# Moving the degree normalisation and the chunk-key preparation from the start of a message pass into the static tail steps of the group pipeline, with small reorderings at the pass start

A Trainium2 kernel in raw Bass, reviewed for correctness before it was run.

## The reference

~~~python
import numpy as np
import jax
import jax.numpy as jnp
def _softmax(x, axis=-1):
    return jax.nn.softmax(x, axis=axis)
def _gelu(x):
    return jax.nn.gelu(x, approximate=True)
def _silu(x):
    return jax.nn.silu(x)
def _sigmoid(x):
    return jax.nn.sigmoid(x)
def _layernorm(x, axis=-1, eps=1e-05):
    m = jnp.mean(x, axis=axis, keepdims=True)
    v = jnp.var(x, axis=axis, keepdims=True)
    return (x - m) / jnp.sqrt(v + eps)
def _scatter_add(tgt, idx, src, axis=0):
    return tgt.at[idx].add(src)
def _segment_sum(src, seg, n):
    return jax.ops.segment_sum(src, seg, n)
kernel_name = 'mk_gnn_resnorm_d2_gnn_r32_5f3256'
def setup_inputs(seed: int=0):
    np.random.seed(seed)
    _w = jnp.asarray
    def _rec_inputs():
        import jax
        import jax.numpy as jnp
        _gk = jax.random.key(seed)
        x = -0.0003713 + 1 * jax.random.normal(jax.random.fold_in(_gk, 1), (3125, 128), jnp.float32)
        _s = jax.random.randint(jax.random.fold_in(_gk, 2), (50000,), 0, 3125, jnp.int32)
        _d = jax.random.randint(jax.random.fold_in(_gk, 3), (50000,), 0, 3125, jnp.int32)
        _loop = jnp.arange(3125, dtype=jnp.int32)
        src = jnp.concatenate([_s, _d, _loop])
        dst = jnp.concatenate([_d, _s, _loop])
        _o = jnp.argsort(dst, stable=True)
        src = src[_o]
        dst = dst[_o]
        edge_attr_32 = 0.000312547 + 1.00004 * jax.random.normal(jax.random.fold_in(_gk, 11), (103125, 32), jnp.float32)
        edge_weight = jax.random.uniform(jax.random.fold_in(_gk, 13), (103125,), jnp.float32, 0.0, 1)
        return (x, src, dst, edge_attr_32, edge_weight)
    x, src, dst, edge_attr_32, edge_weight = _rec_inputs()
    def _L0_gnn_setup():
        import jax, jax.numpy as jnp
        import numpy as np
        N = 3125
        E = 15625
        C_IN = 128
        C_OUT = 128
        C_EDGE = 32
        MESSAGE_STEPS = 2
        def _xavier(key, fan_in, fan_out):
            limit = float(np.sqrt(6.0 / (fan_in + fan_out)))
            return jax.random.uniform(key, (fan_in, fan_out), jnp.float32, -limit, limit)
        key = jax.random.key(seed)
        k = jax.random.split(key, 6)
        x = jax.random.normal(k[0], (N, C_IN), jnp.float32)
        edge_index = jax.random.randint(k[1], (2, E), 0, N, jnp.int64)
        edge_attr = jax.random.normal(k[2], (E, C_EDGE), jnp.float32)
        We1 = _xavier(k[3], 2 * C_IN + C_EDGE, C_OUT)
        be1 = jnp.zeros((C_OUT,), jnp.float32)
        We2 = _xavier(k[4], C_OUT, C_OUT)
        be2 = jnp.zeros((C_OUT,), jnp.float32)
        bias = jnp.zeros((C_OUT,), jnp.float32)
        return {'x': x, 'edge_index': edge_index, 'edge_attr': edge_attr, 'We1': We1, 'be1': be1, 'We2': We2, 'be2': be2, 'bias': bias}
    _L0_gnn_all = _L0_gnn_setup()
    _L0_gnn_in = {k: v for k, v in _L0_gnn_all.items() if k in ('We1', 'be1', 'We2', 'be2', 'bias')}
    del _L0_gnn_all
    def _L1_gnn_setup():
        import jax, jax.numpy as jnp
        import numpy as np
        N_NODES = 3125
        N_EDGES = 100000
        D = 128
        def gcn_conv(x, weight, bias, edge_index, edge_weight):
            n = x.shape[0]
            src, dst = (edge_index[0], edge_index[1])
            loop = jnp.arange(n, dtype=src.dtype)
            src = jnp.concatenate([src, loop])
            dst = jnp.concatenate([dst, loop])
            ew = jnp.concatenate([edge_weight, jnp.ones((n,), dtype=edge_weight.dtype)])
            deg = jax.ops.segment_sum(ew, dst, num_segments=n)
            dinv = jnp.where(deg > 0, jax.lax.rsqrt(jnp.where(deg > 0, deg, 1.0)), 0.0)
            norm = dinv[src] * ew * dinv[dst]
            h = x @ weight.T
            msg = h[src] * norm[:, None]
            out = jax.ops.segment_sum(msg, dst, num_segments=n)
            return out + bias
        key = jax.random.key(seed)
        k1, k2, k3, k4, k5 = jax.random.split(key, 5)
        x = jax.random.normal(k1, (N_NODES, D), dtype=jnp.float32)
        weight = jax.random.normal(k2, (D, D), dtype=jnp.float32) * (1.0 / np.sqrt(D))
        bias = jax.random.normal(k3, (D,), dtype=jnp.float32) * 0.01
        edge_weight = jax.random.uniform(k4, (N_EDGES,), dtype=jnp.float32)
        edge_index = jax.random.randint(k5, (2, N_EDGES), 0, N_NODES, dtype=jnp.int64 if jax.config.jax_enable_x64 else jnp.int32)
        return {'x': x, 'weight': weight, 'bias': bias, 'edge_weight': edge_weight, 'edge_index': edge_index}
    _L1_gnn_all = _L1_gnn_setup()
    _L1_gnn_in = {k: v for k, v in _L1_gnn_all.items() if k in ('weight', 'bias')}
    del _L1_gnn_all
    return {'x': x, 'src': src, 'dst': dst, 'edge_attr_32': edge_attr_32, 'edge_weight': edge_weight, 'L0_gnn_We1': _L0_gnn_in['We1'], 'L0_gnn_be1': _L0_gnn_in['be1'], 'L0_gnn_We2': _L0_gnn_in['We2'], 'L0_gnn_be2': _L0_gnn_in['be2'], 'L0_gnn_bias': _L0_gnn_in['bias'], 'L1_gnn_weight': _L1_gnn_in['weight'], 'L1_gnn_bias': _L1_gnn_in['bias']}
def reference(x, src, dst, edge_attr_32, edge_weight, L0_gnn_We1, L0_gnn_be1, L0_gnn_We2, L0_gnn_be2, L0_gnn_bias, L1_gnn_weight, L1_gnn_bias):
    import jax
    import jax.numpy as jnp
    def _L0_gnn_ref(x, edge_index, edge_attr, We1, be1, We2, be2, bias):
        import jax, jax.numpy as jnp
        import numpy as np
        N = 3125
        E = 15625
        C_IN = 128
        C_OUT = 128
        C_EDGE = 32
        MESSAGE_STEPS = 2
        def _xavier(key, fan_in, fan_out):
            limit = float(np.sqrt(6.0 / (fan_in + fan_out)))
            return jax.random.uniform(key, (fan_in, fan_out), jnp.float32, -limit, limit)
        ei = edge_index[0]
        ej = edge_index[1]
        h = x
        for _ in range(MESSAGE_STEPS):
            h_i = h[ei]
            h_j = h[ej]
            edge_input = jnp.concatenate([h_i, h_j, edge_attr], axis=-1)
            m_ij = jax.nn.relu(edge_input @ We1 + be1) @ We2 + be2
            m = jax.ops.segment_sum(m_ij, ej, num_segments=N)
            h = h + m
        return h + bias
    def _L1_gnn_ref(x, weight, bias, edge_weight, edge_index):
        import jax, jax.numpy as jnp
        import numpy as np
        N_NODES = 3125
        N_EDGES = 100000
        D = 128
        def gcn_conv(x, weight, bias, edge_index, edge_weight):
            n = x.shape[0]
            src, dst = (edge_index[0], edge_index[1])
            loop = jnp.arange(n, dtype=src.dtype)
            src = jnp.concatenate([src, loop])
            dst = jnp.concatenate([dst, loop])
            ew = jnp.concatenate([edge_weight, jnp.ones((n,), dtype=edge_weight.dtype)])
            deg = jax.ops.segment_sum(ew, dst, num_segments=n)
            dinv = jnp.where(deg > 0, jax.lax.rsqrt(jnp.where(deg > 0, deg, 1.0)), 0.0)
            norm = dinv[src] * ew * dinv[dst]
            h = x @ weight.T
            msg = h[src] * norm[:, None]
            out = jax.ops.segment_sum(msg, dst, num_segments=n)
            return out + bias
        h = gcn_conv(x, weight, bias, edge_index, edge_weight)
        h = jax.nn.relu(h)
        h = h + x
        return h
    edge_index = jnp.stack([src, dst])
    x = _layernorm(x + _L0_gnn_ref(x, edge_index, edge_attr_32, L0_gnn_We1, L0_gnn_be1, L0_gnn_We2, L0_gnn_be2, L0_gnn_bias), axis=-1)
    x = _layernorm(x + _L1_gnn_ref(x, L1_gnn_weight, L1_gnn_bias, edge_weight, edge_index), axis=-1)
    return x
_drawn_inputs = setup_inputs
def setup_inputs(seed=0):
    import zlib
    import numpy as np
    out = dict(_drawn_inputs(seed))
    spreads = {'L0_gnn_be1': (0.0, 0.1), 'L0_gnn_be2': (0.0, 0.1), 'L0_gnn_bias': (0.0, 2.0)}
    factors = {'edge_weight': 21.334, 'L1_gnn_bias': 8.0}
    for name, (base, spread) in spreads.items():
        noise = np.random.default_rng([zlib.crc32(name.encode()), seed]).standard_normal(out[name].shape)
        drawn = base * np.exp(spread * noise) if base else spread * noise
        out[name] = jnp.asarray(drawn.astype(out[name].dtype))
    for name, factor in factors.items():
        out[name] = (out[name] * factor).astype(out[name].dtype)
    return out
~~~

## The kernel before

This version passed the check below.

Parts that the change does not touch are left out, as marked.

~~~python
import concourse.bass as bass
from concourse import mybir
from contextlib import ExitStack
P = 128
NODES = 3125
EDGES = 103125
CE = 32
TILES = 26
NPAD = TILES * P
CH = 8
HALF = CH // 2
GE = CH * P
NG = -(-EDGES // GE)
PAIRS = (NG - 1) // 2
W = 64
CW = 8
HI = -(-NODES // P)
MID = HI * P // 2
BATCHES = (NG - 5) // 4
OWN_AT = CH - 1
PARTS4 = [(0, 6), (6, 6), (12, 6), (18, 7)]
KEYS = HI * CW
NWIN = -(-NODES // W)
OFF = 8191
BLK = 2 * P
NBLK = NPAD // BLK
EPS = 1e-5
TURN = "EPPEPEP" * 2
SIZE = {"E": 2, "P": 1}
def groups_in(items):
    return sum(SIZE[kind] for kind in items)
TG = groups_in(TURN)
TURNS = NG // TG
E_TURN, P_TURN = TURN.count("E"), TURN.count("P")
E_LAST = E_TURN * TURNS
P_LAST = P_TURN * TURNS
E_LAG, P_LAG = 3, 2
QUADS = [(q, min(4, TILES - q)) for q in range(0, TILES, 4)]
PIECES = [(t, min(7, TILES - t)) for t in range(0, TILES, 7)]
OUT_ACT = [t for t in range(1, 20, 2)]
OUT_DVE = [t for t in range(TILES) if t not in OUT_ACT]
OUTS = [(0, 1), (1, 1), (2, 2)] + QUADS[1:]
FULL = NODES // P
REST = NODES - FULL * P
def build(nc, xT, src_g, src_em, src_row, dst_row, dst_em, w_em, eaT, We1, be1, We2, be2, bias0, W1T, bias1,
          out, p_dram, q_dram, z_dram, base_dram, span_dram, cbase_dram):
    f32, bf16, f16, i32 = mybir.dt.float32, mybir.dt.bfloat16, mybir.dt.float16, mybir.dt.int32
    ALU, ACT, AX = mybir.AluOpType, mybir.ActivationFunctionType, mybir.AxisListType
    ctx = ExitStack()
    with ctx:
        def sb(name, shape, dt=f32):
            return ctx.enter_context(nc.sbuf_tensor(name, shape, dt))
        def sem(name):
            return ctx.enter_context(nc.semaphore(name))
# ... lines 55 to 157 left out
        ps = ctx.enter_context(nc.psum_tensor("ps", [P, 8, 512], f32))
        def hot_bf(s):
            return hot[s][:, :, 1, :].bitcast(bf16)[:, :, 0:W]
        def ps_pre(s, h):
            return ps[:, 2 * s + h, :]
        def ps_agg(s):
            return ps[:, 4 + s, 0:W]
        def ps_cw(s):
            return ps[0:4, 4 + s, W:2 * W]
        ps_own = ps[:, 6, :]
        ps_ids = ps[:, 7, :].bitcast(f16)[:, 0:4 * P]
        const_in = sem("const_in")
        meta_in = sem("meta_in")
        grp_in = sem("grp_in")
        x_in = [sem(f"x_in{i}") for i in range(len(PIECES))]
        xs_in = sem("xs_in")
        wpq_in = sem("wpq_in")
        be1_in = sem("be1_in")
        base_out = sem("base_out")
        base_in = sem("base_in")
        pool_const = sem("pool_const")
        dve_const = sem("dve_const")
        bounds = sem("bounds")
        flag_ready = sem("flag_ready")
        rel_ready = sem("rel_ready")
# ... lines 183 to 278 left out
        USES = [PAIRS + 1, PAIRS]
        TAILS = [3 * USES[0] + 2, 3 * USES[1] + 2]
# ... lines 281 to 328 left out
        LAST_USE = 2 * (PAIRS + 1) + P_LAST // 2 + 1
        @block.sync
        def _(sp):
            sp.dma_start(dgrp, dst_row.rearrange("(g c p) -> g c p", c=CH, p=P)).then_inc(grp_in, 16)
            sp.dma_start(wpq[:, :, :], We1[0:2 * P, :].rearrange("(a f) n -> f a n", a=2)).then_inc(wpq_in, 16)
            for i in range(0, len(PIECES), 2):
                cols = slice(PIECES[i][0] * P, min(sum(PIECES[i]) * P, NODES))
                sp.dma_start(hT[:, cols], xT[:, cols]).then_inc(x_in[i], 16)
            sp.dma_start(be1_bc[:, :], be1.rearrange("(a n) -> a n", a=1).to_broadcast([P, P])).then_inc(be1_in, 16)
            sp.dma_start(dsts[:, :], dst_em).then_inc(meta_in, 16)
            sp.wait_ge(bounds, 10)
            sp.dma_start(base_dram.rearrange("(n a) -> n a", a=1), bint[:, :]).then_inc(base_out, 16)
            sp.dma_start(span_dram.rearrange("(n a) -> n a", a=2), spans[:, :]).then_inc(base_out, 16)
# ... lines 342 to 346 left out
            sp.dma_start(base_row[:, :], brow).then_inc(base_in, 16)
            sp.dma_start(base_bc[:, :], brow.to_broadcast([P, NG])).then_inc(base_in, 16)
            sp.dma_start(span_row[:, :], span_dram.rearrange("(a n) -> a n", a=1)).then_inc(base_in, 16)
            sp.dma_start(cbase, cbase_dram.rearrange("(a n) -> a n", a=1).to_broadcast([P, NG * CH])
# ... lines 351 to 356 left out
            for p in range(3):
# ... lines 358 to 377 left out
                with sp.If(fast == 1):
                    def load(g, s, k, j, q):
# ... lines 380 to 383 left out
                        row = dst_row[bass.ds(g * GE, GE)].rearrange("(a n) -> a n", a=1)
                        sp.dma_start(dbc[s][:, :], row.to_broadcast([W, GE])).then_inc(dbc_in[s], 16)
                        if old:
                            if first:
# ... lines 388 to 439 left out
        def _(pool):
# ... lines 441 to 450 left out
            pool.iota(row_id[:, :], pattern=[[P, HI]], base=-MID, channel_multiplier=1,
                      allow_small_or_imprecise_dtypes=True).then_inc(pool_const, 1)
            pool.memset(cw[:, :], 0.0).then_inc(pool_const, 1)
            pool.memset(aggT[:, :], 0.0).then_inc(pool_const, 1)
            pool.wait_ge(pool_const, 9)
# ... lines 456 to 509 left out
        def _(pe):
# ... lines 511 to 531 left out
            for p in range(3):
                if p < 2:
                    for a, copied, done in ((0, p_copied, p_mm), (1, q_copied, q_mm)):
                        for j in range(TILES // 2):
# ... lines 536 to 541 left out
                            for t in (2 * j, 2 * j + 1):
                                if a == 0 and p == 0 and t % PIECES[0][1] == 0:
                                    pe.wait_ge(x_in[t // PIECES[0][1]], 16)
                                mm = nc.tensor.matmul(ps[:, 4 * a + j % 4, (t % 2) * P:(t % 2 + 1) * P],
                                                      hT[:, t * P:(t + 1) * P], wpq[:, a, :], start=True, stop=True)
                            mm.then_inc(done, 1)
                    pe.wait_ge(p_copied, 13 * (p + 1))
                    pe.wait_ge(q_copied, 13 * (p + 1))
                if p == 0:
                    pe.wait_ge(flag_ready, 1)
                    fast = pe.value_load(flag[0:1, 0:1], min_val=0, max_val=1)
                    pe.wait_ge(const_in, 16 * 5)
                    pe.wait_ge(pool_const, 10)
                    pe.wait_ge(dve_const, 8)
                    for s in range(2):
                        pe.wait_ge(rhs_const[s], 16)
                if p == 1:
                    for t in range(TILES):
                        mm = nc.tensor.matmul(ps[:, 7, t:t + 1], cw[:, t * P:(t + 1) * P], parts[:, 0:1],
                                              start=True, stop=True)
                    mm.then_inc(deg_mm, 1)
                with pe.If(fast == 1):
                    def turn_ids(q):
                        for i in range(4):
                            col = own_ids[:, bass.ds(q * 4 + 3 + i, 1)].to_broadcast([P, P])
                            tr = nc.tensor.transpose(ps_ids[:, i * P:(i + 1) * P], col, ident16[:, :])
                        tr.then_inc(ids_turned, 1)
                    def own_part(j, q):
                        done = batch(p, q) * 4 + j
                        pe.wait_ge(shot_made, done + 1)
                        if j == 3 and not (type(q) is int and q == BATCHES - 1):
                            turn_ids(q + 1)
                        if j == 0:
# ... lines 575 to 580 left out
                        for t in range(t0, t0 + n):
                            for k in range(3):
                                mm = nc.tensor.matmul(ps_own, p_part[k][:, t, :],
                                                      shot[j % 2][:, t - t0, :, :].rearrange("p j e -> p (j e)"),
                                                      start=(t == 0 and k == 0), stop=(t == HI - 1 and k == 2))
                        mm.then_inc(own_mm, 1)
                    def products(g, s, k, j, q):
                        n = nth(p, g)
# ... lines 589 to 612 left out
                        sum_products(p, s, HALF, CH).then_inc(scat_mm, 1)
                    def step(g, s, k, j, q):
                        if q is not None:
                            own_part(j, q)
                        if type(g) is not int:
                            products(g + 1, 1 - s, k + s, (j + 1) % 4, q + 1 if j == 3 else q)
                        elif g < NG - 1:
                            products(g + 1, 1 - s, k + s, (g + 2) % 4, (g + 2) // 4)
                        sums(g, s)
                    def adjacency(q, m, first):
                        n = q * 2 + m
                        for b in range(CH // 2):
                            if b % 2 == 0:
                                pe.wait_ge(ehot_made, 2 * n + b // 2 + 1)
                            if not (first and m == 0):
                                pe.wait_ge(adj_copied, (n - 1) * (CH // 2) + b + 1)
                            for c in (2 * b, 2 * b + 1):
                                mm = nc.tensor.matmul(ps[:, b, (c % 2) * KEYS:(c % 2 + 1) * KEYS],
                                                      low[m][:, c, :], khot[m][:, c, :], start=True, stop=True)
                            mm.then_inc(adj_mm, 1)
                    def block_sums(q, slot, first):
                        pe.wait_ge(adj_copied, (q + 1) * CH)
                        if not first:
                            pe.wait_ge(part_copied, q)
                        for t in range(HI):
                            mm = nc.tensor.matmul(ps[:, 6, 0:P], blocks[slot][:, t, :], node_b[:, t, :],
                                                  start=(t == 0), stop=(t == HI - 1))
                        mm.then_inc(part_mm, 1)
                    def merge_sums(q, slot, added):
                        pe.wait_ge(part_copied, q + 1)
# ... lines 643 to 647 left out
                    def scatter3(m, slot, i, at, added):
                        for h in range(2):
                            pe.wait_ge(rows_in[slot][h], rows_of3(h, i, at) if at is not None else
                                       rows_before3(slot, h) + 16 * HALF * (P_LAST // 2 + 1))
                        pe.wait_ge(photw_made, m + 1)
# ... lines 653 to 655 left out
                    def step3(i, at, g, n):
                        r = TURN[:at].count(TURN[at])
                        start = type(i) is int
                        if TURN[at] == "P":
                            scatter3(n, r % 2, i, at, None if start and r < 2 else adds(i, at))
                            return
                        adjacency(n, 0, start and r == 0)
                        if not (start and r < 2):
                            merge_sums(n - 2, (r + 1) % 3, None if start and r == 2 else adds(i, at))
                        if not (start and r < 1):
                            block_sums(n - 1, (r + 1) % 2, start and r == 1)
                        adjacency(n, 1, False)
                    if p < 2:
                        if p == 0:
                            pe.wait_ge(ids_kept, 2)
                        else:
                            pe.wait_ge(dchain, 1)
                        turn_ids(0)
                        products(0, 0, 1, 1, 0)
                        own_part(0, 0)
                        groups(pe, step)
                    else:
                        turns(pe, step3)
                        done = TG * TURNS - 2 * E_LAG - P_LAG
                        merge_sums(E_LAST - 2, (E_LAST - 2) % 3, done + 2)
                        block_sums(E_LAST - 1, 1, False)
                        merge_sums(E_LAST - 1, (E_LAST - 1) % 3, done + 6)
                        scatter3(P_LAST, 0, None, None, done + 3)
                with pe.Else():
                    with pe.Fori(0, NG) as g:
                        n = nth(p, g)
                        if p < 2:
                            pe.wait_ge(g_lhs, n + 1)
                            pe.wait_ge(g_ea, 16 * (n + 1))
                            pe.wait_ge(g_qw, 16 * (n + 1))
                            for h in range(2):
                                last = pre_products(0, h)
                            last.then_inc(g_pre, 1)
                            pe.wait_ge(g_relu, n + 1)
# ... lines 695 to 715 left out
                if p == 1:
                    pe.wait_ge(agg_clear, 3)
                    pe.wait_ge(dchain, 1)
                    for b in range(NBLK + 2):
                        if b < NBLK:
# ... lines 721 to 746 left out
            for q, (t0, n) in enumerate(QUADS):
                if q >= 4:
                    pe.wait_ge(y_scaled, QUADS[q - 4][0] + QUADS[q - 4][1])
                for t in range(t0, t0 + n):
                    mm = nc.tensor.matmul(ps[:, q % 4, (t - t0) * P:(t - t0 + 1) * P],
                                          aggT[:, t * P:(t + 1) * P], w1t[:, :], start=True, stop=True)
                mm.then_inc(y_mm, 1)
        @block.scalar
        def _(act):
# ... lines 756 to 762 left out
            for p in range(3):
                if p < 2:
# ... lines 765 to 776 left out
                    if p == 0:
                        act.wait_ge(flag_ready, 1)
                        fast = act.value_load(flag[0:1, 0:1], min_val=0, max_val=1)
                    if p == 0:
                        act.wait_ge(meta_in, 48)
                        for k in range(3):
                            if k:
                                act.wait_ge(w_split, 2 * k)
                            split_weight(k)
                    else:
                        act.wait_ge(dchain, 3)
                        nc.scalar.activation(dtmp[:, :], dtmp[:, :], ACT.Sqrt).then_inc(ln_std, 1)
                    with act.If(fast == 1):
                        def one_hots(g, s, k):
                            n = nth(p, g)
                            act.wait_ge(dbc_in[s], 16 * used(p, s, k))
                            if again(p, g):
                                act.wait_ge(pre_mm, 2 * (n - 1))
                            nc.scalar.activation(lhs[s][0:W, :], dbc[s][:, :], ACT.Abs,
# ... lines 796 to 807 left out
                            added = gathered(g)
                            act.wait_ge(pre_added, 2 * n + 1)
                            m = msg[s][:, 0:HALF, :]
                            nc.scalar.activation(m, m, ACT.Relu).then_inc(relu_done, 1)
                            act.wait_ge(pre_added, 2 * n + 2)
                            if added < CH:
                                nc.scalar.activation(msg[s][:, added, :], ps_pre(s, 1)[:, (added % HALF) * P:], ACT.Relu)
                            m = msg[s][:, HALF:added, :]
                            nc.scalar.activation(m, m, ACT.Relu).then_inc(relu_done, 1)
                        for q, (t0, n) in enumerate(QUADS):
                            n = min(n, HI - t0)
                            nc.scalar.copy(p_part[0][:, t0:t0 + n, :], node_a[:, t0:t0 + n, :]).then_inc(part_cut, 1)
                        for q, (t0, n) in enumerate(QUADS):
                            n = min(n, HI - t0)
                            act.wait_ge(part_left, 2 * len(QUADS) * p + q + 1)
                            nc.scalar.copy(p_part[1][:, t0:t0 + n, :], rest[:, t0:t0 + n, :]).then_inc(part_cut, 1)
                        act.wait_ge(rel_ready, 2)
                        one_hots(0, 0, 1)
                        groups(act, relu)
                    with act.Else():
                        with act.Fori(0, NG) as g:
                            act.wait_ge(g_add, 2 * nth(p, g) + 2)
                            nc.scalar.activation(msg[0][:, :, :], msg[0][:, :, :], ACT.Relu).then_inc(g_relu, 1)
                if p == 1:
                    act.wait_ge(p_out, 2 * 16 * len(QUADS))
                    for q, (t0, n) in enumerate(QUADS):
                        act.wait_ge(u_tr, q + 1)
                        nc.scalar.copy(node_a[:, t0:t0 + n, :],
                                       ps[:, q % 4, 0:n * P].rearrange("p (t f) -> p t f", f=P)).then_inc(u_copied, 1)
                    act.wait_ge(ln_var, TILES)
                    nc.scalar.activation(std[:, :], mv[:, :, 1], ACT.Sqrt, bias=eps[:, 0:1]).then_inc(ln_std, 1)
# ... lines 839 to 843 left out
                    for q, (t0, n) in enumerate(QUADS):
                        act.wait_ge(z_tr, q + 1)
                        nc.scalar.copy(aggT[:, t0 * P:(t0 + n) * P], ps[:, q % 4, 0:n * P]).then_inc(z_copied, 1)
            def twice_x():
                act.wait_ge(ln_scale, 4)
# ... lines 849 to 851 left out
            with act.If(fast == 1):
                def copy_block(q, m, slot, first):
                    if not first:
                        act.wait_ge(part_mm, q - 1)
                    for b in range(CH // 2):
                        act.wait_ge(adj_mm, (q * 2 + m) * (CH // 2) + b + 1)
                        k = (m * CH + 2 * b) * CW
                        nc.scalar.copy(blocks[slot][:, :, k:k + 2 * CW].rearrange("p t (c j) -> p c t j", c=2),
                                       ps[:, b, 0:2 * KEYS].rearrange("p (c t j) -> p c t j", c=2, t=HI)
                                       ).then_inc(adj_copied, 1)
                def copy_sums(q, first):
                    act.wait_ge(part_mm, q + 1)
                    if not first:
                        act.wait_ge(merge_mm, q)
                    nc.scalar.copy(part[:, :], ps[:, 6, 0:P]).then_inc(part_copied, 1)
                def step3(i, at, g, n):
                    r = TURN[:at].count(TURN[at])
# ... lines 869 to 901 left out
        def _(dve):
            V = nc.vector
            V.memset(hT[:, NODES:NPAD], 0.0).then_inc(dve_const, 1)
            V.memset(be2_row[:, :], 0.0).then_inc(dve_const, 1)
            V.memset(parts[:, :], 1.0).then_inc(dve_const, 1)
            dve.wait_ge(dve_const, 3)
            V.memset(parts[0:1, :], 0.0).then_inc(dve_const, 1)
            V.memset(ones[:, :], 1.0).then_inc(dve_const, 1)
            V.memset(eps[:, :], EPS).then_inc(dve_const, 1)
            for s in range(2):
# ... lines 912 to 914 left out
            dve.wait_ge(grp_in, 16)
            V.tensor_reduce(cmin[:, :], dgrp, AX.X, ALU.min).then_inc(bounds, 1)
            V.scalar_tensor_tensor(dreal, dgrp, float(NODES), dgrp, ALU.is_lt, ALU.mult
                                   ).then_inc(bounds, 1)
            dve.wait_ge(bounds, 2)
            V.tensor_reduce(cmax[:, :], dreal, AX.X, ALU.max).then_inc(bounds, 1)
            V.tensor_reduce(bmin[:, :], cmin[:, :], AX.X, ALU.min).then_inc(bounds, 1)
            V.tensor_copy(cint[:, :], cmin[:, :]).then_inc(bounds, 1)
            dve.wait_ge(bounds, 5)
            V.tensor_reduce(bmax[:, :], cmax[:, :], AX.X, ALU.max).then_inc(bounds, 1)
            V.tensor_tensor(cspan[:, :], cmax[:, :], cmin[:, :], ALU.subtract).then_inc(bounds, 1)
            V.tensor_copy(bint[:, :], bmin[:, :]).then_inc(bounds, 1)
            dve.wait_ge(bounds, 8)
            V.tensor_tensor(spans[:, 0:1], bmax[:, :], bmin[:, :], ALU.subtract).then_inc(bounds, 1)
            V.tensor_reduce(spans[:, 1:2], cspan[:, :], AX.X, ALU.max).then_inc(bounds, 1)
            def flags():
                dve.wait_ge(base_in, 64)
                V.tensor_reduce(span_max[:, :], span_row[:, :].rearrange("a (n k) -> a k n", k=2), AX.X, ALU.max
                                ).then_inc(bounds, 1)
                dve.wait_ge(bounds, 11)
                V.tensor_single_scalar(fits[:, 0:1], span_max[:, 0:1], float(W), ALU.is_lt).then_inc(bounds, 1)
                V.tensor_single_scalar(fits[:, 1:2], span_max[:, 1:2], float(CW), ALU.is_lt).then_inc(bounds, 1)
                dve.wait_ge(bounds, 13)
                V.tensor_tensor(flag[:, :], fits[:, 0:1], fits[:, 1:2], ALU.mult).then_inc(flag_ready, 1)
            def chunk_keys():
                V.tensor_single_scalar(src_hi, srcs, 7, ALU.arith_shift_right).then_inc(chunk_ready, 1)
                V.tensor_single_scalar(srcs, srcs, P - 1, ALU.bitwise_and).then_inc(chunk_ready, 1)
                V.tensor_tensor(key[:, :], dsts[:, :], cbase, ALU.subtract).then_inc(chunk_ready, 1)
                V.tensor_scalar(lane_hi[:, :], lane[:, :], CH * CW - 1, CW.bit_length() - 1, ALU.bitwise_and,
                                ALU.arith_shift_right).then_inc(chunk_ready, 1)
                V.tensor_single_scalar(lane_lo[:, :], lane[:, :], CW - 1, ALU.bitwise_and).then_inc(chunk_ready, 1)
                dve.wait_ge(chunk_ready, 5)
                V.tensor_copy(lo[:, :], srcs).then_inc(chunk_ready, 1)
                V.scalar_tensor_tensor(key[:, :], src_hi, float(CW), key[:, :], ALU.mult, ALU.add
                                       ).then_inc(chunk_ready, 1)
                V.tensor_copy(lane_hif[:, :], lane_hi[:, :]).then_inc(chunk_ready, 1)
                V.tensor_copy(lane_lof[:, :], lane_lo[:, :]).then_inc(chunk_ready, 1)
                dve.wait_ge(chunk_ready, 9)
                V.tensor_scalar(mine[:, :], iota_row[:, 0:CH], lane_hif[:, 0:1], None, ALU.is_equal
                                ).then_inc(chunk_ready, 1)
                dve.wait_ge(chunk_ready, 10)
                V.tensor_tensor(picked.rearrange("r (g c) -> r g c", c=CH), cbase.rearrange("r (g c) -> r g c", c=CH),
                                mine[:, :].unsqueeze(1).to_broadcast([P, NG, CH]), ALU.mult).then_inc(chunk_ready, 1)
                dve.wait_ge(chunk_ready, 11)
                V.tensor_reduce(mcol[:, :], picked.rearrange("r (g c) -> r g c", c=CH), AX.X, ALU.add
                                ).then_inc(chunk_ready, 1)
                dve.wait_ge(chunk_ready, 12)
# ... lines 962 to 970 left out
            def weigh(s, g):
                return V.tensor_tensor(hot[s][:, :, 1, :], hot[s][:, :, 0, :],
                                       ws[:, bass.ds(g * CH, CH)].unsqueeze(2).to_broadcast([P, CH, W]), ALU.mult)
            def join():
                dve.wait_ge(m_added, NBLK)
                dve.wait_ge(cb_added, NBLK)
                V.scalar_tensor_tensor(xTs[:, :], hT[:, :], bias0_col[:, 0:1], xTs[:, :], ALU.add, ALU.add
                                       ).then_inc(x_joined, 1)
                dve.wait_ge(ln_std, 1)
                V.reciprocal(dtmp[:, :], dtmp[:, :]).then_inc(dchain, 1)
                dve.wait_ge(dchain, 4)
                V.tensor_tensor(dinv[:, :], dtmp[:, :], dmask[:, :], ALU.mult).then_inc(dchain, 1)
            def fast_steps(eng, scatter_hots, table_parts, vector_step, add_window, p):
                scatter_hots(0, 0)
# ... lines 985 to 998 left out
            for p in range(3):
                if p < 2:
# ... lines 1001 to 1010 left out
                    if p == 0:
# ... lines 1012 to 1014 left out
                        V.tensor_scalar(base_p[:, :], base_bc[:, :], iota_col[:, 0:1], None, ALU.add
                                        ).then_inc(rel_ready, 1)
                        dve.wait_ge(meta_in, 48)
                        V.tensor_tensor(drel[:, :].rearrange("p (g c) -> p g c", c=CH),
                                        dsts[:, :].rearrange("p (g c) -> p g c", c=CH),
                                        base_bc[:, :].unsqueeze(2).to_broadcast([P, NG, CH]), ALU.subtract
                                        ).then_inc(rel_ready, 1)
                    if p == 0:
                        V.tensor_scalar(own_ids[:, :].unsqueeze(2),
                                        srcs.rearrange("r (g c) -> r g c", c=CH)[:, :, OWN_AT:], float(MID), None,
                                        ALU.subtract).then_inc(ids_kept, 1)
                        V.tensor_copy(ident16[:, :], ident[:, :]).then_inc(ids_kept, 1)
                        weight_left(0)
                        weight_left(1)
                        dve.wait_ge(w_kept, 3)
                        dve.wait_ge(rel_ready, 2)
                        dve.wait_ge(dve_const, 8)
                        dve.wait_ge(const_in, 16 * 5)
                    else:
                        dve.wait_ge(deg_mm, 1)
                        V.tensor_scalar_add(deg[:, :], ps[:, 7, 0:TILES], 1.0).then_inc(dchain, 1)
                        dve.wait_ge(dchain, 1)
                        V.tensor_single_scalar(dmask[:, :], deg[:, :], 0.0, ALU.is_gt).then_inc(dchain, 1)
                        dve.wait_ge(dchain, 2)
                        V.tensor_copy(dtmp[:, :], ones[:, 0:1].to_broadcast([P, TILES])).then_inc(bounds, 1)
                        dve.wait_ge(bounds, 14)
                        V.copy_predicated(dtmp[:, :], dmask[:, :].bitcast(mybir.dt.uint32), deg[:, :]
                                          ).then_inc(dchain, 1)
                        dve.wait_ge(agg_clear, 2)
                with dve.If(fast == 1):
                    def add_window(g, s):
                        n = nth(p, g)
                        dve.sem_inc(passed, 1)
                        b = dve.value_load(base_row[0:1, bass.ds(g, 1)], min_val=0, max_val=NODES - 1)
                        dve.wait_ge(scat_mm, n + 1)
                        if p == 0:
                            c = cw[:, bass.ds(b, W)]
                            V.tensor_tensor(c, c, ps_cw(s), ALU.add)
                        a = aggT[:, bass.ds(b, W)]
# ... lines 1054 to 1062 left out
                    def table_parts():
# ... lines 1064 to 1078 left out
                        own_hots(1, 0)
                    def own_hots(j, q):
                        done = batch(p, q) * 4 + j
                        if j == 0:
                            dve.wait_ge(ids_turned, batch(p, q) + 1)
                        if not (p == 0 and type(q) is int and q == 0 and j < 2):
                            dve.wait_ge(own_mm, done - 1)
                        t0, n = PARTS4[j]
                        for t in range(t0, t0 + n):
                            last = V.tensor_scalar(shot[j % 2][:, t - t0, :, :].rearrange("p j e -> p (j e)"), ps_ids,
                                                   row_id[:, t:t + 1], None, ALU.is_equal)
                        last.then_inc(shot_made, 1)
                    def vector_step(g, s, k, j, q):
                        n = nth(p, g)
                        more = type(g) is not int or g < NG - 1
                        if q is not None and j < 3:
                            own_hots(j + 1, q)
                        elif q is not None and not (type(q) is int and q == BATCHES - 1):
                            own_hots(0, q + 1)
                        if again(p, g):
                            dve.wait_ge(scat_mm, n - 1)
                        for h in range(2):
                            dve.wait_ge(rows_in[s][h], rows_of(p, s, h, g, k))
                            dve.wait_ge(pre_mm, 2 * n + h + 1)
                            c0, c1 = h * HALF, min((h + 1) * HALF, gathered(g))
                            V.tensor_tensor(msg[s][:, c0:c1, :],
                                            ps_pre(s, h)[:, 0:(c1 - c0) * P].rearrange("p (c f) -> p c f", f=P),
                                            gat[s][:, c0:c1, :], ALU.add).then_inc(pre_added, 1)
                        if type(g) is not int or g > 0:
                            if again(p, g):
                                dve.wait_ge(agg_added, n - 1)
                            add_window(g - 1, 1 - s)
                        if more:
                            scatter_hots(g + 1, 1 - s)
                        if type(g) is int and g == 1:
                            (chunk_keys if p == 0 else join)()
                    def add_sums(kind, g, n, bank, before):
                        if before is None:
                            dve.wait_ge(z_copied, len(QUADS))
                        for m in range(SIZE[kind]):
                            dve.sem_inc(passed, 1)
                            b = dve.value_load(base_row[0:1, bass.ds(g + m, 1)], min_val=0, max_val=NODES - 1)
                            dve.wait_ge(merge_mm if kind == "E" else pscat_mm, n + 1)
                            if before is not None or m > 0:
                                dve.wait_ge(sums_added, m if before is None else before + m)
                            a = aggT[:, bass.ds(b, W)]
                            V.tensor_tensor(a, a, ps[:, bank, m * W:(m + 1) * W], ALU.add).then_inc(sums_added, 1)
                    def e_hots(g, q, m, first):
                        if not first:
                            dve.wait_ge(adj_mm, ((q - 1) * 2 + m + 1) * (CH // 2))
                        for c in range(CH):
# ... lines 1130 to 1133 left out
                            if c % HALF == HALF - 1:
                                last.then_inc(ehot_made, 1)
                    def e_windows(g, q, slot, first):
                        if not first:
                            dve.wait_ge(merge_mm, q - 2)
# ... lines 1139 to 1144 left out
                        last.then_inc(mrg_made, 1)
                    def p_hots(g, m, slot, first):
                        if not first:
                            dve.wait_ge(pscat_mm, m - 1)
# ... lines 1149 to 1185 left out
                        dve.wait_ge(sums_added, done)
                    if p < 2:
                        fast_steps(dve, scatter_hots, table_parts, vector_step, add_window, p)
                    V.memset(scratch[:, :], 0.0).then_inc(agg_clear, 1)
                with dve.Else():
                    if p == 2:
                        dve.wait_ge(z_copied, len(QUADS))
                        twice_x()
                    if p == 1:
                        join()
                    if p == 0:
                        chunk_keys()
                        V.memset(lhs[0][0:W, :], 0.0).then_inc(g_group, 1)
                    with dve.Fori(0, NG) as g:
                        n = nth(p, g)
                        dve.wait_ge(g_group, n + 1)
                        if p < 2:
                            V.tensor_single_scalar(idxd[:, :], dsts[:, bass.ds(g * CH, CH)], float(NPAD - 1),
                                                   ALU.min).then_inc(g_idxd, 1)
                            V.memset(iota_win[:, :], 0.0).then_inc(g_lhs, 1)
                            dve.wait_ge(g_rows, 16 * CH * (n + 1))
                            dve.wait_ge(g_pre, n + 1)
                            V.tensor_tensor(msg[0][:, :, :], ps[:, 0:2, :].rearrange("p h (c f) -> p (h c) f", f=P),
                                            gat[0][:, :, :], ALU.add).then_inc(g_add, 1)
                            dve.wait_ge(g_rowsq, 16 * CH * (n + 1))
# ... lines 1211 to 1232 left out
                if p == 0:
                    dve.wait_ge(xs_in, 16)
                    dve.wait_ge(chunk_ready, 14)
                    for b in range(NBLK):
                        cols = slice(b * BLK, (b + 1) * BLK)
                        dve.wait_ge(cb_mm, b + 1)
                        V.tensor_tensor(xTs[:, cols], ps[:, b % 4, 0:BLK], xTs[:, cols], ALU.add).then_inc(cb_added, 1)
                        dve.wait_ge(m_mm, b + 1)
                        dve.wait_ge(cb_added, b + 1)
                        V.tensor_tensor(hT[:, cols], ps[:, 4 + b % 4, 0:BLK], xTs[:, cols], ALU.add
                                        ).then_inc(m_added, 1)
                if p == 1:
# ... lines 1245 to 1263 left out
                    dve.wait_ge(ln_rstd, 1)
                    dve.wait_ge(dchain, 5)
                    dve.wait_ge(ln_var, TILES)
                    V.tensor_tensor(zscale[:, :], rstd[:, :], dinv[:, :], ALU.mult).then_inc(ln_scale, 1)
# ... lines 1268 to 1281 left out
            for q, (t0, n) in enumerate(QUADS):
                y = node_a[:, t0:t0 + n, :]
                dve.wait_ge(y_scaled, t0 + n)
                V.tensor_tensor(y, y, bias1_bc[:, :].unsqueeze(1).to_broadcast([P, n, P]), ALU.add).then_inc(y_made, 1)
                dve.wait_ge(y_made, 2 * q + 1)
                V.scalar_tensor_tensor(y, y, 0.0, x1[:, t0:t0 + n, :], ALU.max, ALU.add).then_inc(y_made, 1)
# ... lines 1288 to 1302 left out
def kernel(**inputs):
# ... lines 1304 to 1325 left out
    args = {n: nc.dram_tensor(n, a.shape, mybir.dt.from_np(a.dtype), kind="ExternalInput").ap()
            for n, a in arrays.items()}
    out = nc.dram_tensor("out", (NODES, P), f32, kind="ExternalOutput").ap()
    scratch = {n: nc.dram_tensor(n, (NPAD, P), f32, kind="Internal").ap() for n in ("p_dram", "q_dram", "z_dram")}
    build(nc, out=out, base_dram=nc.dram_tensor("base_dram", (NG,), i32, kind="Internal").ap(),
          cbase_dram=nc.dram_tensor("cbase_dram", (NG * CH,), i32, kind="Internal").ap(),
          span_dram=nc.dram_tensor("span_dram", (2 * NG,), f32, kind="Internal").ap(), **scratch, **args)
# ... lines 1333 to 1335 left out
~~~

## The change

The second message pass began with a serial chain: degree matmuls on PE, mask and select on the Vector engine, a square root on ScalarE, and a PE wait before the first index transposes. The change moves that chain to groups 94 to 97, after the last own-chunk batch has released PSUM bank 7. The chunk-key work of the first pass moves to groups 96 and 97 in two halves. At the start of a pass, the first group's sum and the next scatter one-hots now precede `own_hots`, and in pass 1 ScalarE builds its first one-hots before the second table part.

~~~diff
--- before.py
+++ after.py
@@ -17,8 +17,9 @@
 HI = -(-NODES // P)
 MID = HI * P // 2
 BATCHES = (NG - 5) // 4
 OWN_AT = CH - 1
+DEG_AT = 4 * BATCHES - 2
 PARTS4 = [(0, 6), (6, 6), (12, 6), (18, 7)]
 KEYS = HI * CW
 NWIN = -(-NODES // W)
 OFF = 8191
@@ -164,8 +165,9 @@
             return ps[:, 4 + s, 0:W]
         def ps_cw(s):
             return ps[0:4, 4 + s, W:2 * W]
         ps_own = ps[:, 6, :]
+        ps_deg = ps[:, 7, 0:TILES]
         ps_ids = ps[:, 7, :].bitcast(f16)[:, 0:4 * P]
         const_in = sem("const_in")
         meta_in = sem("meta_in")
         grp_in = sem("grp_in")
@@ -554,11 +556,11 @@
                     pe.wait_ge(pool_const, 10)
                     pe.wait_ge(dve_const, 8)
                     for s in range(2):
                         pe.wait_ge(rhs_const[s], 16)
-                if p == 1:
+                def degree_products():
                     for t in range(TILES):
-                        mm = nc.tensor.matmul(ps[:, 7, t:t + 1], cw[:, t * P:(t + 1) * P], parts[:, 0:1],
+                        mm = nc.tensor.matmul(ps_deg[:, t:t + 1], cw[:, t * P:(t + 1) * P], parts[:, 0:1],
                                               start=True, stop=True)
                     mm.then_inc(deg_mm, 1)
                 with pe.If(fast == 1):
                     def turn_ids(q):
@@ -618,8 +620,10 @@
                             products(g + 1, 1 - s, k + s, (j + 1) % 4, q + 1 if j == 3 else q)
                         elif g < NG - 1:
                             products(g + 1, 1 - s, k + s, (g + 2) % 4, (g + 2) // 4)
                         sums(g, s)
+                        if p == 1 and type(g) is int and g == DEG_AT:
+                            degree_products()
                     def adjacency(q, m, first):
                         n = q * 2 + m
                         for b in range(CH // 2):
                             if b % 2 == 0:
@@ -667,10 +671,8 @@
                         adjacency(n, 1, False)
                     if p < 2:
                         if p == 0:
                             pe.wait_ge(ids_kept, 2)
-                        else:
-                            pe.wait_ge(dchain, 1)
                         turn_ids(0)
                         products(0, 0, 1, 1, 0)
                         own_part(0, 0)
                         groups(pe, step)
@@ -681,8 +683,10 @@
                         block_sums(E_LAST - 1, 1, False)
                         merge_sums(E_LAST - 1, (E_LAST - 1) % 3, done + 6)
                         scatter3(P_LAST, 0, None, None, done + 3)
                 with pe.Else():
+                    if p == 1:
+                        degree_products()
                     with pe.Fori(0, NG) as g:
                         n = nth(p, g)
                         if p < 2:
                             pe.wait_ge(g_lhs, n + 1)
@@ -782,9 +786,9 @@
                         for k in range(3):
                             if k:
                                 act.wait_ge(w_split, 2 * k)
                             split_weight(k)
-                    else:
+                    def degree_roots():
                         act.wait_ge(dchain, 3)
                         nc.scalar.activation(dtmp[:, :], dtmp[:, :], ACT.Sqrt).then_inc(ln_std, 1)
                     with act.If(fast == 1):
                         def one_hots(g, s, k):
@@ -813,19 +817,26 @@
                             if added < CH:
                                 nc.scalar.activation(msg[s][:, added, :], ps_pre(s, 1)[:, (added % HALF) * P:], ACT.Relu)
                             m = msg[s][:, HALF:added, :]
                             nc.scalar.activation(m, m, ACT.Relu).then_inc(relu_done, 1)
+                            if p == 1 and type(g) is int and g == DEG_AT + 2:
+                                degree_roots()
                         for q, (t0, n) in enumerate(QUADS):
                             n = min(n, HI - t0)
                             nc.scalar.copy(p_part[0][:, t0:t0 + n, :], node_a[:, t0:t0 + n, :]).then_inc(part_cut, 1)
+                        if p == 1:
+                            one_hots(0, 0, 1)
                         for q, (t0, n) in enumerate(QUADS):
                             n = min(n, HI - t0)
                             act.wait_ge(part_left, 2 * len(QUADS) * p + q + 1)
                             nc.scalar.copy(p_part[1][:, t0:t0 + n, :], rest[:, t0:t0 + n, :]).then_inc(part_cut, 1)
-                        act.wait_ge(rel_ready, 2)
-                        one_hots(0, 0, 1)
+                        if p == 0:
+                            act.wait_ge(rel_ready, 2)
+                            one_hots(0, 0, 1)
                         groups(act, relu)
                     with act.Else():
+                        if p == 1:
+                            degree_roots()
                         with act.Fori(0, NG) as g:
                             act.wait_ge(g_add, 2 * nth(p, g) + 2)
                             nc.scalar.activation(msg[0][:, :, :], msg[0][:, :, :], ACT.Relu).then_inc(g_relu, 1)
                 if p == 1:
@@ -935,9 +946,9 @@
                 V.tensor_single_scalar(fits[:, 0:1], span_max[:, 0:1], float(W), ALU.is_lt).then_inc(bounds, 1)
                 V.tensor_single_scalar(fits[:, 1:2], span_max[:, 1:2], float(CW), ALU.is_lt).then_inc(bounds, 1)
                 dve.wait_ge(bounds, 13)
                 V.tensor_tensor(flag[:, :], fits[:, 0:1], fits[:, 1:2], ALU.mult).then_inc(flag_ready, 1)
-            def chunk_keys():
+            def chunk_lanes():
                 V.tensor_single_scalar(src_hi, srcs, 7, ALU.arith_shift_right).then_inc(chunk_ready, 1)
                 V.tensor_single_scalar(srcs, srcs, P - 1, ALU.bitwise_and).then_inc(chunk_ready, 1)
                 V.tensor_tensor(key[:, :], dsts[:, :], cbase, ALU.subtract).then_inc(chunk_ready, 1)
                 V.tensor_scalar(lane_hi[:, :], lane[:, :], CH * CW - 1, CW.bit_length() - 1, ALU.bitwise_and,
@@ -948,8 +959,9 @@
                 V.scalar_tensor_tensor(key[:, :], src_hi, float(CW), key[:, :], ALU.mult, ALU.add
                                        ).then_inc(chunk_ready, 1)
                 V.tensor_copy(lane_hif[:, :], lane_hi[:, :]).then_inc(chunk_ready, 1)
                 V.tensor_copy(lane_lof[:, :], lane_lo[:, :]).then_inc(chunk_ready, 1)
+            def chunk_columns():
                 dve.wait_ge(chunk_ready, 9)
                 V.tensor_scalar(mine[:, :], iota_row[:, 0:CH], lane_hif[:, 0:1], None, ALU.is_equal
                                 ).then_inc(chunk_ready, 1)
                 dve.wait_ge(chunk_ready, 10)
@@ -1030,18 +1042,19 @@
                         dve.wait_ge(rel_ready, 2)
                         dve.wait_ge(dve_const, 8)
                         dve.wait_ge(const_in, 16 * 5)
                     else:
-                        dve.wait_ge(deg_mm, 1)
-                        V.tensor_scalar_add(deg[:, :], ps[:, 7, 0:TILES], 1.0).then_inc(dchain, 1)
-                        dve.wait_ge(dchain, 1)
-                        V.tensor_single_scalar(dmask[:, :], deg[:, :], 0.0, ALU.is_gt).then_inc(dchain, 1)
-                        dve.wait_ge(dchain, 2)
-                        V.tensor_copy(dtmp[:, :], ones[:, 0:1].to_broadcast([P, TILES])).then_inc(bounds, 1)
-                        dve.wait_ge(bounds, 14)
-                        V.copy_predicated(dtmp[:, :], dmask[:, :].bitcast(mybir.dt.uint32), deg[:, :]
-                                          ).then_inc(dchain, 1)
                         dve.wait_ge(agg_clear, 2)
+                def degrees():
+                    dve.wait_ge(deg_mm, 1)
+                    V.tensor_scalar_add(deg[:, :], ps_deg, 1.0).then_inc(dchain, 1)
+                    dve.wait_ge(dchain, 1)
+                    V.tensor_single_scalar(dmask[:, :], deg[:, :], 0.0, ALU.is_gt).then_inc(dchain, 1)
+                    dve.wait_ge(dchain, 2)
+                    V.tensor_copy(dtmp[:, :], ones[:, 0:1].to_broadcast([P, TILES])).then_inc(bounds, 1)
+                    dve.wait_ge(bounds, 14)
+                    V.copy_predicated(dtmp[:, :], dmask[:, :].bitcast(mybir.dt.uint32), deg[:, :]
+                                      ).then_inc(dchain, 1)
                 with dve.If(fast == 1):
                     def add_window(g, s):
                         n = nth(p, g)
                         dve.sem_inc(passed, 1)
@@ -1090,9 +1103,12 @@
                         last.then_inc(shot_made, 1)
                     def vector_step(g, s, k, j, q):
                         n = nth(p, g)
                         more = type(g) is not int or g < NG - 1
-                        if q is not None and j < 3:
+                        first = type(g) is int and g == 0
+                        if first:
+                            pass
+                        elif q is not None and j < 3:
                             own_hots(j + 1, q)
                         elif q is not None and not (type(q) is int and q == BATCHES - 1):
                             own_hots(0, q + 1)
                         if again(p, g):
@@ -1109,10 +1125,18 @@
                                 dve.wait_ge(agg_added, n - 1)
                             add_window(g - 1, 1 - s)
                         if more:
                             scatter_hots(g + 1, 1 - s)
-                        if type(g) is int and g == 1:
-                            (chunk_keys if p == 0 else join)()
+                        if first:
+                            own_hots(j + 1, q)
+                        if p == 0 and type(g) is int and g == DEG_AT + 2:
+                            chunk_lanes()
+                        if p == 0 and type(g) is int and g == DEG_AT + 3:
+                            chunk_columns()
+                        if p == 1 and type(g) is int and g == DEG_AT + 1:
+                            degrees()
+                        if p == 1 and type(g) is int and g == DEG_AT + 3:
+                            join()
                     def add_sums(kind, g, n, bank, before):
                         if before is None:
                             dve.wait_ge(z_copied, len(QUADS))
                         for m in range(SIZE[kind]):
@@ -1191,11 +1215,13 @@
                     if p == 2:
                         dve.wait_ge(z_copied, len(QUADS))
                         twice_x()
                     if p == 1:
+                        degrees()
                         join()
                     if p == 0:
-                        chunk_keys()
+                        chunk_lanes()
+                        chunk_columns()
                         V.memset(lhs[0][0:W, :], 0.0).then_inc(g_group, 1)
                     with dve.Fori(0, NG) as g:
                         n = nth(p, g)
                         dve.wait_ge(g_group, n + 1)
~~~

## The check

The check is the build for the chip, then a run in the instruction-level simulator with its race detector on. The run must end, and the outputs must be finite and agree with the reference within bounds. The ways it can end:

A. it passes
B. a data race: two accesses to the same memory (SBUF, PSUM or DRAM) that nothing orders, a PSUM bank conflict among them
C. a semaphore race: a wait that different increments can meet, or an increment or clear that is not ordered with a wait and can change what the wait sees
D. deadlock or hang: instructions wait on each other for ever, whether the build finds the cycle, the simulator stops, or the run times out
E. NaN or inf turns up in an output or on the way
F. wrong values: finite, but they differ from the reference by more than the check allows
G. a read of memory that was never written or still holds another tile's data, or an access out of bounds
H. the build refuses the kernel: no space, an operand or instruction that the hardware rules do not allow, or a check of the builder such as low-precision accumulation
I. the chip stops the program with an error

## The review, before the run

**Constants.** NG = 101 and BATCHES = 24, so `DEG_AT` = 94. Up to g = 94, step g carries j = (g+1)%4 and q = (g+1)//4, so g = 94 is (j=3, q=23), the last own part. The existing test `type(q) is int and q == BATCHES - 1` only works if that step is unrolled. The equality tests for 94 to 97 should therefore fire once each, although `groups` is not shown.

**PSUM bank 7.** `ps_deg` overlaps `ps_ids`.
- The last Vector read of `ps_ids` is `own_hots(3, 23)`, issued in step 93.
- PE step 94 first runs `own_part(3, 23)`, which waits `shot_made >= done + 1`. `degree_products()` follows in PE order, so the write is ordered after the read.
- No `turn_ids` comes later in pass 1.
- The next use of the bank is the block after the groups, which still has `pe.wait_ge(dchain, 1)`.
- At the start of pass 1, `turn_ids(0)` only needs the Q table out of bank 7. `pe.wait_ge(q_copied, 13 * (p + 1))` gives that, so the dropped dchain wait is not missed.

The Trainium skill's PSUM page says a `first_mm` matmul clears written-bits over the whole bank. Nothing accumulates in bank 7 then, so this is harmless.

**Semaphore counts.**
- dchain still goes 1, 2, 3 in `degrees`, then 4, 5 in `join`.
- bounds reaches 14 once.
- ln_std gets the degree root first and the layernorm root second.
- chunk_ready reaches 9 after `chunk_lanes`. `chunk_columns` carries it on to the 14 awaited after pass 0.

**Deadlock.**
- Vector step 95 waits `deg_mm`. PE issues those matmuls after `sums(94)` with no further wait.
- ScalarE waits dchain 3 after relu 96, and `degrees` ended in step 95.
- `join` in step 97 waits ln_std 1, after ScalarE has already produced what step 97 needs from relu 96. No cycle appears.
- In step 0, PE needs only `own_hots(0,0)` and `(1,0)` before `products(1)` and `sums(0)`. Both come from `table_parts`, so delaying `own_hots(2,0)` is safe.
- `one_hots(0, 0, 1)` in pass 1 now waits on dbc before the second cut. The visible part of that load has no dependence on `part_cut`.

**Slot parity.** Group 100 and the next pass's group 0 share slot 0. `pre_mm >= 2 * (n - 1)` = 200 does not cover group 100. The table copies of pass 1 should: they wait on PE matmuls issued after all of pass 0. `hot[0]` is covered by the final `add_window`, which waits scat_mm 101.

**Data lifetime.**
- `cw` is accumulated only under `p == 0`, so reading it late is fine.
- `own_ids` is taken from `srcs` before the in-place mask, and that mask now runs later.
- `cbase`, `src_hi` and `picked` look like views of other buffers. Their last uses move from group 1 to groups 96 and 97, and their owners are not shown.
- A hidden wait on `chunk_ready` or `x_joined` inside a DMA loop would now stall. None is visible.

**Else branch.** `degree_products`, `degree_roots` and `degrees` are each called before use.

**Numerics.** The same operations run on the same values.

**Least trusted place.** This is ScalarE at the start of pass 1. `act.wait_ge(dchain, 3)` used to stand between the table copies and `nc.scalar.copy(p_part[0]..., node_a...)`. It also implied p_copied, because PE waited for that before the degree matmuls. In pass 0 the `w_split` round trip does the same job. If the hidden copy block has no p_copied wait of its own, pass 1 reads `node_a` with nothing ordering it after the write. The skill's VectorE page warns that engine order alone does not make a read-after-write safe, and this code uses self-waits throughout for that reason. That style makes an explicit wait likely, but no shown line closes the point.

Chances: A 0.63, B 0.17, C 0.02, D 0.08, E 0.01, F 0.04, G 0.02, H 0.02, I 0.01.

Forecast: A

## The result

The version passed the check. It also gave the right result on a Trainium2 chip.

## An earlier try

An earlier version of this change failed with a data race:

~~~text
PsumBankConflict: PSUM bank conflict (core 0): PE WRITE(ps) and the earlier DVE READ(ps) both use PSUM bank 4, partitions 0-31, and nothing orders them: the earlier instruction is DVE instruction #2408 and engine PE is only synchronized with DVE instructions through #2407. Two engines may not access one 2048-byte PSUM bank within the same 32-partition quadrant at the same time, reads included and whether or not their bytes overlap (here partitions 0-127 on DVE and 0-127 on PE): the bank is one single-ported RAM per partition and the hardware does not arbitrate. On trn2 the NEFF runs to completion and NRT reports TRAINIUM_NC_ERROR_TYPE_PSUM_COLLISION (NRT_EXEC_COMPLETED_WITH_ERR, code 1004), a colliding read can return corrupted data and a colliding Activation or DVE write is mostly dropped; measured for every pairing of a PE write, an Activation read or write and a DVE read or write in one block, clean across quadrants and across banks. Order the two with a semaphore wait, or put them on different banks. (neuron-cc's scheduler fences such pairs, in a pass concourse does not run; Tile serializes the accesses to each PSUM bank.)
[cut]
~~~

From that version to this one:

~~~diff
--- before.py
+++ after.py
@@ -12,19 +12,19 @@
 GE = CH * P
 NG = -(-EDGES // GE)
 PAIRS = (NG - 1) // 2
 W = 64
 CW = 8
 HI = -(-NODES // P)
 MID = HI * P // 2
 BATCHES = (NG - 5) // 4
 OWN_AT = CH - 1
-DEG_AT = 4 * BATCHES - 3
+DEG_AT = 4 * BATCHES - 2
 PARTS4 = [(0, 6), (6, 6), (12, 6), (18, 7)]
 KEYS = HI * CW
 NWIN = -(-NODES // W)
 OFF = 8191
 BLK = 2 * P
 NBLK = NPAD // BLK
 EPS = 1e-5
 TURN = "EPPEPEP" * 2
 SIZE = {"E": 2, "P": 1}
@@ -160,19 +160,19 @@
         def hot_bf(s):
             return hot[s][:, :, 1, :].bitcast(bf16)[:, :, 0:W]
         def ps_pre(s, h):
             return ps[:, 2 * s + h, :]
         def ps_agg(s):
             return ps[:, 4 + s, 0:W]
         def ps_cw(s):
             return ps[0:4, 4 + s, W:2 * W]
         ps_own = ps[:, 6, :]
-        ps_deg = ps[:, 4, P:P + TILES]
+        ps_deg = ps[:, 7, 0:TILES]
         ps_ids = ps[:, 7, :].bitcast(f16)[:, 0:4 * P]
         const_in = sem("const_in")
         meta_in = sem("meta_in")
         grp_in = sem("grp_in")
         x_in = [sem(f"x_in{i}") for i in range(len(PIECES))]
         xs_in = sem("xs_in")
         wpq_in = sem("wpq_in")
         be1_in = sem("be1_in")
         base_out = sem("base_out")
~~~

## Which parts matter

Each of these was run through the same check:

- the change without its part at lines 820 to 828 (from `for q, (t0, n) in enumerate(QUADS):`) of the kernel before: passed the check

## Why

**Bank 7 before the degree write.** This place decides it. NG = 101 and BATCHES = 24, so `DEG_AT` = 94. Up to g = 94, step g carries j = (g + 1) % 4 and q = (g + 1) // 4. Vector step 93 has j = 2, q = 23 and issues `own_hots(3, 23)`, the last read of `ps_ids` in the pass. PE step 94 has j = 3, q = 23, so `own_part` runs `pe.wait_ge(shot_made, done + 1)` for those hots. `degree_products()` stands at the end of that step and follows the wait on the same engine. No later `turn_ids` runs, because its guard excludes q == BATCHES - 1.

**Bank 7 after the degree write.** `degrees()` waits on `deg_mm`, and its read of `ps_deg` raises `dchain` to 1. The PE block after the groups of pass 1 still has `pe.wait_ge(dchain, 1)`. At the start of pass 1 the dropped dchain wait is not missed: no degree data is in the bank yet, and `pe.wait_ge(q_copied, 13 * (p + 1))` covers the Q table.

**What the earlier try shows.** It put the degrees at `ps[:, 4, P:P + TILES]` with `DEG_AT` = 93. Bank 4 is also `ps_agg(0)`. The tool reported a PE write against an earlier DVE read in bank 4 that nothing orders. Disjoint columns did not help, since the message says the rule holds "whether or not their bytes overlap". By the code there are two candidates:
- The degree write after `sums(93)` against the read in `add_window(92, 0)`, which follows the message adds in vector step 93.
- The next sums into bank 4 against the read of `ps_deg`.

The message does not name the pair. Its adjacent ids, #2407 and #2408, fit the first better: that read is the next Vector data instruction after the second message add, while several stand between the adds of step 94 and the read of `ps_deg`. Bank and step changed together, so neither was tested alone.

**Bank and step taken singly (not run).** Bank 7 with `DEG_AT` = 93 would lose the direct wait, since PE step 93 has only `own_part(2, 23)`. It need not be a race: `own_hots(3, 23)` stands before the message adds of vector step 93, and `sums(93)` consumes those messages after ScalarE's relu, so that chain should still order the write, though the wait inside `sums` is left out. Bank 4 with 94 would write the bank right after `sums(94)`, just when `add_window(94)` may start to read it.

**No cycle.** In code order, PE step 94 issues `products(95)`, `sums(94)` and the degree matmuls. Vector step 95 then waits on `deg_mm`. ScalarE waits for `dchain` 3 after relu 96, and vector step 97 waits for `ln_std` 1. By the shown lines, each wait looks back to work that needs nothing the waiter issues later. In step 0, `own_hots(2, 0)` runs later, but PE needs it only in step 1.

**Counts.** `dchain` runs 1, 2, 3 in `degrees` and 4, 5 in `join`. `bounds` goes from 13 to 14 once. `chunk_ready` reaches 9 after `chunk_lanes`, which is what `chunk_columns` waits for.

**The early one-hots.** With the part at lines 820 to 828 left out, the kernel also passed. Both orders of `one_hots(0, 0, 1)` and the second cut in pass 1 are therefore accepted. The wait on `rel_ready` is now only in pass 0. ScalarE met it there, and no shown line lowers the semaphore.

**Not settled.** ScalarE's copies from `node_a` in pass 1 no longer stand behind `dchain` 3. The detector accepted them, but the lines that order them are left out. The lifetime of `cbase`, now longer, rests on the pass. Which side of `If(fast == 1)` ran is not shown, so the moved calls in the other branch may be unexercised.

## On a chip

This version also gave the right result on a Trainium2 chip, for whichever branch its inputs select. The PSUM page of the Trainium skill says colliding reads can return wrong data near the edge of the overlap window without the error being raised, so one good chip run alone would not prove the banks ordered; the detector's pass and the waits on `shot_made` and `dchain` carry that.

## The review in hindsight

The forecast was right. The deciding step was the trace of bank 7: last read in vector step 93, `own_part(3, 23)` waiting for it in PE step 94, and "which still has `pe.wait_ge(dchain, 1)`" behind it. The earlier try shows that the bank of the degree columns was a real hazard, and the review took that place first.

It spent most of its doubt on ScalarE's copies from `node_a` at the start of pass 1. The pass shows that doubt was unfounded for what the check ran, but the lines that would close it are left out, so keeping it open was fair.

One small gap is real. The diff also removes `act.wait_ge(rel_ready, 2)` from pass 1, and the review does not mention it. It is harmless because ScalarE already met that wait in pass 0.

## What to carry to other kernels

When a small result is moved into a pipeline that is still running, check its PSUM bank as a whole: disjoint columns do not separate PE from a Vector read in the same quadrant. Find the last reader of the bank before the new write and the first writer after the new read, and name the wait for each. When the write is tied to a step number, count out which waits in that step carry the last reader's completion, those that pass through a third engine included, and whether the reader stands before or after the instruction that those waits follow.
